# A change to a kernel

A Trainium2 kernel in raw Bass. Each change is traced through the code before it is run; then its result is given, and at the end why.

## The inputs

From the reference program:

~~~python
kernel_name = 'mk_dlrm_tower_d1_rec_r8_87a5d5'
~~~

The reference program's inputs, by name, type and shape:

~~~text
dense_ctx: float32 [2048, 16]
ids: int32 [2048, 32]
tbl_0: float32 [1250, 64]
tbl_1: float32 [1250, 64]
tbl_2: float32 [1250, 64]
tbl_3: float32 [12500, 64]
tbl_4: float32 [125000, 64]
tbl_5: float32 [1250, 64]
tbl_6: float32 [125000, 64]
tbl_7: float32 [1000, 64]
tbl_8: float32 [1000, 64]
tbl_9: float32 [1000, 64]
tbl_10: float32 [125000, 64]
tbl_11: float32 [1000, 64]
tbl_12: float32 [1000, 64]
tbl_13: float32 [1250, 64]
tbl_14: float32 [1250, 64]
tbl_15: float32 [1000, 64]
tbl_16: float32 [1250, 64]
tbl_17: float32 [1000, 64]
tbl_18: float32 [1000, 64]
tbl_19: float32 [12500, 64]
tbl_20: float32 [1000, 64]
tbl_21: float32 [1250, 64]
tbl_22: float32 [1000, 64]
tbl_23: float32 [1250, 64]
tbl_24: float32 [1000, 64]
tbl_25: float32 [1000, 64]
tbl_26: float32 [12500, 64]
tbl_27: float32 [1000, 64]
tbl_28: float32 [1000, 64]
tbl_29: float32 [1250, 64]
tbl_30: float32 [1250, 64]
tbl_31: float32 [1250, 64]
W_top1: float32 [512, 512]
b_top1: float32 [512]
W_top2: float32 [512, 256]
b_top2: float32 [256]
W_top3: float32 [256, 1]
~~~

## The kernel

This version passes the check below.

~~~python
from contextlib import ExitStack
from itertools import chain, islice
import concourse.bass as bass
from concourse import mybir
F32 = mybir.dt.float32
F32R = mybir.dt.float32r
F16 = mybir.dt.float16
I32 = mybir.dt.int32
ALU = mybir.AluOpType
ACT = mybir.ActivationFunctionType
BATCH, FIELDS, DIM, CTX = 2048, 32, 64, 16
P = 128
UNIT = 2 * P
UNITS = BATCH // UNIT
SELECTED = [7, 8, 9, 11, 12, 15, 17, 18, 20, 22, 24, 25]
GATHERED = [f for f in range(FIELDS) if f not in SELECTED]
N_SEL, N_GAT = len(SELECTED), len(GATHERED)
KROWS = 125
PARTS = 2
RING = 4
SEL_BANK = 2
STAGES = N_SEL // SEL_BANK
GAT_BANK = 4
Q = 4
CH = FIELDS // Q
ROUNDS = 2
PER_ROUND = 32 // ROUNDS
H1, H2 = 512, 256
J1, J2 = H1 // P, H2 // P
def grouped(fields, size):
    return [fields[i:i + size] for i in range(0, len(fields), size)]
def runs(fields):
    out, i = [], 0
    while i < len(fields):
        k = i + 1
        step = fields[k] - fields[i] if k < len(fields) else 1
        while k < len(fields) and fields[k] - fields[k - 1] == step:
            k += 1
        out.append((i, fields[i], step, k - i))
        i = k
    return out
SEL_GROUPS, GAT_GROUPS = grouped(SELECTED, SEL_BANK), grouped(GATHERED, GAT_BANK)
NS = len(SEL_GROUPS)
NG = len(GAT_GROUPS) + 1
GROUPS = NS + NG
AHEAD = RING // SEL_BANK
assert GROUPS % 2 == 0 or UNITS % 2 == 0
def pair_row(n, m):
    return n * (2 * FIELDS - 1 - n) // 2 + m - n - 1
W1_LOADS = 1 + sum(((n + 1) % CH > 0) + (-(-(n + 1) // CH) < Q) for n in range(FIELDS - 1))
def bank_of(b, g):
    return (b * GROUPS + g) % 2
def dlrm_tower_kernel(nc, dense_ctx, ids, tables, w1, b1, w2, b2, w3, out):
    chunks = [tables[f].shape[0] // KROWS for f in SELECTED]
    first_chunk = [sum(chunks[:i]) for i in range(N_SEL)]
    most = max(chunks)
    stage_chunks = [(first_chunk[SEL_BANK * g], sum(chunks[SEL_BANK * g:SEL_BANK * (g + 1)])) for g in range(STAGES)]
    with ExitStack() as ctx:
        def sb(name, shape, dt):
            return ctx.enter_context(nc.sbuf_tensor(name, shape, dt))
        def psum(name, shape, dt):
            return ctx.enter_context(nc.psum_tensor(name, shape, dt))
        def sem(name):
            return ctx.enter_context(nc.semaphore(name))
        ident = sb("ident", [P, P], F32)
        row_ids = {c: sb(f"row_ids{c}", [P, c], F32) for c in sorted(set(chunks))}
        ids_sel = sb("ids_sel", [P, BATCH // P, N_SEL], F32)
        ids_t = sb("ids_t", [N_SEL, BATCH], F16)
        ids_unit = [sb(f"ids_unit{b}", [P, 2, FIELDS], I32) for b in range(2)]
        ctx_unit = [sb(f"ctx_unit{b}", [P, 2, 32], F32) for b in range(2)]
        ids_wide = [sb(f"ids_wide{b}", [P, N_SEL, UNIT], F16) for b in range(2)]
        tabs = sb("tabs", [KROWS, sum(chunks), PARTS, DIM], F32R)
        onehot = [sb(f"onehot{r}", [KROWS, most, UNIT], F32R) for r in range(RING)]
        rows0 = sb("rows0", [P, N_GAT, 2, DIM], F32)
        rows1_prods = sb("rows1_prods", [P, N_GAT * 2 * DIM + CH * UNIT], F32)
        rows = [rows0[:], rows1_prods[:, 0:N_GAT * 2 * DIM].rearrange("p (k h d) -> p k h d", k=N_GAT, h=2)]
        prods = rows1_prods[:, N_GAT * 2 * DIM:].rearrange("p (c s) -> p c s", c=CH)
        moved = [sb(f"moved{b}", [P, SEL_BANK, P], F32) for b in range(2)]
        vecs = sb("vecs", [P, P, FIELDS], F32)
        prods_hi = sb("prods_hi", [P, CH, UNIT], F32R)
        prods_lo = sb("prods_lo", [P, CH, UNIT], F32R)
        w1_hi = sb("w1_hi", [P, CH, H1], F32R)
        w1_lo = sb("w1_lo", [P, CH, H1], F32R)
        w2_sb = sb("w2_sb", [P, J1, H2], F32)
        w3_sb = sb("w3_sb", [P, J2], F32)
        b1_sb = sb("b1_sb", [P, J1], F32)
        b2_sb = sb("b2_sb", [P, J2], F32)
        h1 = sb("h1", [P, J1, UNIT], F32)
        h2_ids = sb("h2_ids", [P, 4 * UNIT], F32)
        h2 = h2_ids[:, 0:J2 * UNIT].rearrange("p (j s) -> p j s", j=J2)
        ids_all = h2_ids[:, J2 * UNIT:].bitcast(I32).rearrange("p (t f) -> p t f", f=FIELDS)
        y = [sb(f"y{b}", [1, UNIT], F32) for b in range(2)]
        w1_stage = rows1_prods[:, 0:CH * H1].rearrange("p (c j) -> p c j", c=CH)
        stage = [h1[0:KROWS].rearrange("p j s -> p (j s)").rearrange("p (k d) -> p k d", d=DIM),
                 h2_ids[0:KROWS].rearrange("p (k d) -> p k d", d=DIM)]
        assert max(k for _, k in stage_chunks) * DIM <= J1 * UNIT
        vecs_ps = psum("vecs_ps", [P, 2, 512], F32)
        prods_ps = psum("prods_ps", [P, ROUNDS, 2, PER_ROUND, FIELDS], F32)
        h1_ps = psum("h1_ps", [P, J1, UNIT], F32)
        h2_ps = prods_ps[:, 0, 0, :, :].rearrange("p i m -> p (i m)").rearrange("p (j s) -> p j s", j=J2)
        y_ps = prods_ps[0:1, 0, 1, 0:UNIT // FIELDS, :].rearrange("p i m -> p (i m)")
        idt_ps = prods_ps[0:N_SEL].rearrange("p r h i m -> p (r h i m)")
        def sel_bank(bank):
            return vecs_ps[:, bank, :].rearrange("p (k h s) -> p k h s", k=SEL_BANK, h=2)
        def gat_bank(bank):
            return vecs_ps[:, bank, :].rearrange("p (k s) -> p k s", k=GAT_BANK)
        def of_round(t, r):
            return t.rearrange("p c (x i) -> p c x i", i=32)[:, :, :, PER_ROUND * r:PER_ROUND * (r + 1)]
        ids_scratch = nc.dram_tensor("ids_scratch", (N_SEL, BATCH), F16, kind="Internal").ap()
        ids_all_in = sem("ids_all_in")
        ids_in = [sem(f"ids_in{b}") for b in range(2)]
        ctx_in = [sem(f"ctx_in{b}") for b in range(2)]
        wide_in = [sem(f"wide_in{b}") for b in range(2)]
        stage_in = [sem(f"stage_in{b}") for b in range(2)]
        scratch_out = sem("scratch_out")
        w1_in = sem("w1_in")
        w_in = sem("w_in")
        rows_in = [sem(f"rows_in{b}") for b in range(2)]
        y_out = [sem(f"y_out{b}") for b in range(2)]
        ident_zero = sem("ident_zero")
        ident_ready = sem("ident_ready")
        row_ids_ready = sem("row_ids_ready")
        w1_zero = sem("w1_zero")
        ctx_zero = sem("ctx_zero")
        ids_float = sem("ids_float")
        ids_turned = sem("ids_turned")
        ids_t_ready = sem("ids_t_ready")
        tabs_hi_ready = sem("tabs_hi_ready")
        tabs_ready = sem("tabs_ready")
        w1_hi_ready = sem("w1_hi_ready")
        w1_ready = sem("w1_ready")
        onehot_ready = sem("onehot_ready")
        first_used = sem("first_used")
        group_full = sem("group_full")
        moved_ready = sem("moved_ready")
        sel_emptied = sem("sel_emptied")
        gat_emptied = sem("gat_emptied")
        gram_full = sem("gram_full")
        prods_step = sem("prods_step")
        hi_ready = sem("hi_ready")
        lo_ready = sem("lo_ready")
        h1_full = sem("h1_full")
        h1_ready = sem("h1_ready")
        h2_full = sem("h2_full")
        h2_ready = sem("h2_ready")
        y_full = sem("y_full")
        y_free = sem("y_free")
        y_ready = sem("y_ready")
        passed = {e: sem(f"passed_{e}") for e in ("pe", "pool", "sp")}
        block = ctx.enter_context(nc.Block())
        @block.sync
        def _(sp):
            def load_unit(n, b):
                sp.dma_start(ids_unit[b][:], ids[bass.ds(n * UNIT, UNIT), :].rearrange("(h p) f -> p h f", p=P))\
                  .then_inc(ids_in[b], 16)
                sp.dma_start(ctx_unit[b][:, :, 0:CTX],
                             dense_ctx[bass.ds(n * UNIT, UNIT), :].rearrange("(h p) f -> p h f", p=P))\
                  .then_inc(ctx_in[b], 16)
            def load_wide(n, b):
                sp.dma_start(ids_wide[b][:], ids_scratch[:, bass.ds(n * UNIT, UNIT)].partition_broadcast(P))\
                  .then_inc(wide_in[b], 16)
            def load_w1(n):
                q = (n + 1) // CH
                m = n + 1
                if m % CH:
                    sp.dma_start(w1_stage[32 * q + n:32 * q + n + 1, m - CH * q:CH, :],
                                 w1[pair_row(n, m):pair_row(n, m) + CH * (q + 1) - m, :]
                                 .rearrange("(a k) j -> a k j", a=1)).then_inc(w1_in, 16)
                    q += 1
                if q < Q:
                    m = CH * q
                    sp.dma_start(w1_stage[32 * q + n:P:32, :, :],
                                 w1[pair_row(n, m):pair_row(n, m) + CH * (Q - q), :]
                                 .rearrange("(q k) j -> q k j", k=CH)).then_inc(w1_in, 16)
            sp.sem_inc(y_free, 2)
            sp.dma_start(ids_all, ids.rearrange("(t p) f -> p t f", p=P)).then_inc(ids_all_in, 16)
            sp.wait_ge(ctx_zero, 2)
            load_unit(0, 0)
            sp.wait_ge(w1_zero, 1)
            sp.dma_start(w1_stage[0:CTX, 0, :], w1[FIELDS * (FIELDS - 1) // 2:, :]).then_inc(w1_in, 16)
            for n in range(FIELDS - 1):
                load_w1(n)
            sp.wait_ge(scratch_out, 16)
            load_wide(1, 1)
            load_unit(1, 1)
            sp.dma_start(b1_sb[:], b1.rearrange("(c p) -> p c", p=P), allow_slow_non_contiguous=True)\
              .then_inc(w_in, 16)
            sp.dma_start(b2_sb[:], b2.rearrange("(c p) -> p c", p=P), allow_slow_non_contiguous=True)\
              .then_inc(w_in, 16)
            sp.dma_start(w3_sb[:], w3.rearrange("(c p) a -> p (c a)", p=P), allow_slow_non_contiguous=True)\
              .then_inc(w_in, 16)
            sp.dma_start(w2_sb[:], w2.rearrange("(c p) j -> p c j", p=P)).then_inc(w_in, 16)
            def load_next(n, i, b):
                sp.wait_ge(rows_in[b], 16 * 2 * N_GAT * (i + 1))
                sp.sem_inc(passed["sp"], 1)
                sp.wait_ge(group_full, GROUPS * (n + 2))
                sp.sem_inc(passed["sp"], 1)
                load_unit(n + 2, b)
                sp.wait_ge(onehot_ready, N_SEL * (n + 1))
                sp.sem_inc(passed["sp"], 1)
                load_wide(n + 2, b)
            def store(n, i, b):
                sp.wait_ge(y_ready, n + 2)
                sp.sem_inc(passed["sp"], 1)
                sp.dma_start(out[bass.ds(n * UNIT, UNIT), :].rearrange("s a -> a s"), y[b][:]).then_inc(y_out[b], 16)
                sp.wait_ge(y_out[b], 16 * (i + 1))
                sp.sem_inc(y_free, 1)
            load_next(0, 0, 0)
            with sp.Fori(0, UNITS // 2 - 2) as i:
                load_next(2 * i + 1, i, 1)
                store(2 * i, i, 0)
                load_next(2 * i + 2, i + 1, 0)
                store(2 * i + 1, i, 1)
            load_next(UNITS - 3, UNITS // 2 - 2, 1)
            for n in range(UNITS - 4, UNITS):
                store(n, n // 2, n % 2)
        @block.gpsimd
        def _(pool):
            nc.gpsimd.memset(w1_stage, 0.0).then_inc(w1_zero, 1)
            nc.gpsimd.memset(ident[:], 0.0).then_inc(ident_zero, 1)
            pool.wait_ge(ident_zero, 1)
            nc.gpsimd.affine_select(out=ident[:], in_=ident[:], compare_op=ALU.not_equal, fill=1.0, base=0,
                                    pattern=[[-1, P]], channel_multiplier=1).then_inc(ident_ready, 1)
            for c, t in row_ids.items():
                nc.gpsimd.iota(t[:], pattern=[[1, c]], base=0, channel_multiplier=c,
                               allow_small_or_imprecise_dtypes=True).then_inc(row_ids_ready, 1)
            def gather(i, b):
                pool.wait_ge(ids_in[b], 16 * (i + 1))
                pool.wait_ge(gat_emptied, NG * (2 * i + b + 1))
                pool.sem_inc(passed["pool"], 1)
                for k, f in enumerate(GATHERED):
                    for h in range(2):
                        nc.gpsimd.indirect_dma_start(
                            out=rows[b][:, k, h, :], out_offset=None, in_=tables[f],
                            in_offset=bass.IndirectOffsetOnAxis(ap=ids_unit[b][:, h, f:f + 1], axis=0))\
                          .then_inc(rows_in[b], 16)
            gather(0, 0)
            pool.wait_ge(w1_ready, 1)
            gather(0, 1)
            with pool.Fori(1, UNITS // 2) as i:
                for b in range(2):
                    gather(i, b)
        @block.scalar
        def _(act):
            act.sem_inc(gat_emptied, 2 * NG)
            act.sem_inc(y_ready, 1)
            def gathered(n, b):
                for g, fields in enumerate(GAT_GROUPS):
                    act.wait_ge(group_full, GROUPS * (n + 1) + NS + g + 1)
                    bank = gat_bank(bank_of(b, NS + g))
                    for at, f, step_, count in runs(fields):
                        last = nc.scalar.copy(
                            vecs[:, :, f:f + step_ * (count - 1) + 1:step_].rearrange("p s f -> p f s"),
                            bank[:, at:at + count, :])
                    last.then_inc(gat_emptied, 1)
            def move(n, g, b):
                act.wait_ge(group_full, GROUPS * (n + 1) + g + 1)
                bank = bank_of(b, g)
                nc.scalar.copy(moved[bank][0:DIM], sel_bank(bank)[DIM:P, :, 0, :])
                nc.scalar.copy(moved[bank][DIM:P], sel_bank(bank)[0:DIM, :, 1, :]).then_inc(moved_ready, 1)
            def products(n, r, s):
                if s == 0:
                    act.wait_ge(gram_full, ROUNDS * n + r + 1)
                for q in range(Q):
                    c0 = 1 if q == 0 else 0
                    nc.scalar.copy(
                        of_round(prods[32 * q:32 * q + 32, c0:CH, :], r)
                        .rearrange("p c (h s) i -> p h s i c", h=2)[:, :, s],
                        prods_ps[32 * s:32 * s + 32, r, :, :, CH * q + c0:CH * q + CH])\
                      .then_inc(prods_step, 1)
            def high(n):
                act.wait_ge(prods_step, ROUNDS * Q * Q * (n + 1))
                nc.scalar.copy(prods_hi[:], prods).then_inc(hi_ready, 1)
            def layer1(n, half):
                act.wait_ge(h1_full, 2 * n + half + 1)
                for j in range(2 * half, 2 * half + 2):
                    nc.scalar.activation(h1[:, j, :], h1_ps[:, j, :], ACT.Relu, bias=b1_sb[:, j:j + 1])\
                      .then_inc(h1_ready, 1)
            def layers23(n, b):
                act.wait_ge(h2_full, n + 1)
                for j in range(J2):
                    nc.scalar.activation(h2[:, j, :], h2_ps[:, j, :], ACT.Relu, bias=b2_sb[:, j:j + 1])\
                      .then_inc(h2_ready, 1)
                act.wait_ge(y_full, n + 1)
                act.wait_ge(y_free, n + 1)
                nc.scalar.copy(y[b][:], y_ps).then_inc(y_ready, 1)
            def vectors(n, b):
                gathered(n, b)
                act.wait_ge(group_full, GROUPS * (n + 2))
                act.wait_ge(lo_ready, n + 1)
                bank = bank_of(b, GROUPS - 1)
                nc.scalar.copy(prods[0:32, 0, :], vecs_ps[0:32, bank, 0:UNIT]).then_inc(gat_emptied, 1)
            def step(n, b, before):
                vectors(n, b)
                for g in range(2):
                    move(n + 1, g, 1 - b)
                for r in range(ROUNDS):
                    for s in range(Q):
                        products(n, r, s)
                if before:
                    layer1(n - 1, 0)
                for g in range(2, NS - 2):
                    move(n + 1, g, 1 - b)
                if before:
                    layer1(n - 1, 1)
                high(n)
                for g in range(NS - 2, NS):
                    move(n + 1, g, 1 - b)
                if before:
                    layers23(n - 1, 1 - b)
            def load_stage(g):
                for k in range(SEL_BANK * g, SEL_BANK * (g + 1)):
                    at = first_chunk[k] - stage_chunks[g][0]
                    act.dma_start(stage[g % 2][:, at:at + chunks[k], :],
                                  tables[SELECTED[k]].rearrange("(p c) d -> p c d", c=chunks[k]))\
                       .then_inc(stage_in[g % 2], 16)
            def high_tables(g):
                act.wait_ge(stage_in[g % 2], 16 * SEL_BANK * (g // 2 + 1))
                c0, k = stage_chunks[g]
                nc.scalar.copy(tabs[:, c0:c0 + k, 0, :], stage[g % 2][:, 0:k, :]).then_inc(tabs_hi_ready, 1)
            load_stage(0)
            act.wait_ge(ids_float, 1)
            load_stage(1)
            act.wait_ge(ids_turned, 1)
            nc.scalar.copy(ids_t[:, BATCH // 2:], idt_ps[:, BATCH // 2:]).then_inc(ids_t_ready, 1)
            act.wait_ge(ids_t_ready, 2)
            act.dma_start(ids_scratch, ids_t[:]).then_inc(scratch_out, 16)
            for g in range(STAGES):
                high_tables(g)
                if g == 0:
                    act.wait_ge(scratch_out, 16)
                    act.dma_start(ids_wide[0][:], ids_scratch[:, 0:UNIT].partition_broadcast(P))\
                       .then_inc(wide_in[0], 16)
                if g >= 1 and g + 1 < STAGES:
                    act.wait_ge(tabs_ready, g)
                    load_stage(g + 1)
                if g >= STAGES // 2:
                    move(0, g - STAGES // 2, 0)
            act.wait_ge(w1_in, 16 * W1_LOADS)
            nc.scalar.copy(w1_hi[:], w1_stage).then_inc(w1_hi_ready, 1)
            act.wait_ge(w_in, 16 * 4)
            for g in range(STAGES - STAGES // 2, NS):
                move(0, g, 0)
            step(0, 0, False)
            with act.Fori(0, UNITS // 2 - 1) as i:
                step(2 * i + 1, 1, True)
                step(2 * i + 2, 0, True)
            for half in range(2):
                layer1(UNITS - 2, half)
            layers23(UNITS - 2, 0)
            vectors(UNITS - 1, 1)
            for r in range(ROUNDS):
                for s in range(Q):
                    products(UNITS - 1, r, s)
            high(UNITS - 1)
            for half in range(2):
                layer1(UNITS - 1, half)
            layers23(UNITS - 1, 1)
        @block.vector
        def _(dve):
            dve.sem_inc(lo_ready, 1)
            for b in range(2):
                nc.vector.memset(ctx_unit[b][:], 0.0).then_inc(ctx_zero, 1)
            dve.wait_ge(ids_all_in, 16)
            for at, f, step_, count in runs(SELECTED):
                last = nc.vector.tensor_copy(ids_sel[:, :, at:at + count],
                                             ids_all[:, :, f:f + step_ * (count - 1) + 1:step_])
            last.then_inc(ids_float, 1)
            def low_tables(g):
                c0, k = stage_chunks[g]
                dve.wait_ge(tabs_hi_ready, g + 1)
                nc.vector.tensor_tensor(tabs[:, c0:c0 + k, 1, :], stage[g % 2][:, 0:k, :],
                                        tabs[:, c0:c0 + k, 0, :].bitcast(F32), ALU.subtract).then_inc(tabs_ready, 1)
            def one_hot(n, k, b):
                before = k - RING if k >= RING else N_SEL - 1 - (N_SEL - 1 - k) % RING
                units, g = (n + 1 if k >= RING else n), before // SEL_BANK
                if before % SEL_BANK == 0:
                    dve.wait_ge(first_used, NS * units + g + 1)
                else:
                    dve.wait_ge(group_full, GROUPS * units + g + 1)
                for c in range(chunks[k]):
                    last = nc.vector.tensor_scalar(onehot[k % RING][:, c, :], ids_wide[b][0:KROWS, k, :],
                                                   row_ids[chunks[k]][0:KROWS, c:c + 1], None, ALU.is_equal)
                last.then_inc(onehot_ready, 1)
            def one_hots(n, ks, b):
                for k in ks:
                    one_hot(n, k, b)
            def add(n, g, b):
                dve.wait_ge(moved_ready, NS * n + g + 1)
                bank = bank_of(b, g)
                (_, f, step_, count), = runs(SEL_GROUPS[g])
                for h in range(2):
                    half = slice(DIM * h, DIM * h + DIM)
                    last = nc.vector.tensor_tensor(
                        vecs[half, :, f:f + step_ * (count - 1) + 1:step_].rearrange("p s f -> p f s"),
                        sel_bank(bank)[half, :, h, :], moved[bank][half], ALU.add)
                last.then_inc(sel_emptied, 1)
            def low(n):
                dve.wait_ge(hi_ready, n + 1)
                nc.vector.tensor_tensor(prods_lo[:], prods, prods_hi[:].bitcast(F32), ALU.subtract)\
                  .then_inc(lo_ready, 1)
            def pair(n, g, b):
                one_hots(n, range(SEL_BANK * g, SEL_BANK * (g + 1)), b)
            def step(n, i1, b):
                dve.wait_ge(wide_in[1 - b], 16 * (i1 + 1))
                for g in range(AHEAD):
                    pair(n + 1, g, 1 - b)
                for g in range(2):
                    pair(n + 1, g + AHEAD, 1 - b)
                dve.wait_ge(gram_full, ROUNDS * (n + 1))
                for g in range(2):
                    add(n + 1, g, 1 - b)
                for g in range(2, NS - AHEAD):
                    pair(n + 1, g + AHEAD, 1 - b)
                    add(n + 1, g, 1 - b)
                low(n)
                for g in range(NS - AHEAD, NS):
                    add(n + 1, g, 1 - b)
            dve.wait_ge(ids_turned, 1)
            nc.vector.tensor_copy(ids_t[:, 0:BATCH // 2], idt_ps[:, 0:BATCH // 2]).then_inc(ids_t_ready, 1)
            for g in range(2):
                low_tables(g)
            dve.wait_ge(row_ids_ready, len(row_ids))
            dve.wait_ge(wide_in[0], 16)
            for g in range(NS):
                pair(0, g, 0)
                if g + 2 < STAGES:
                    low_tables(g + 2)
                if g >= AHEAD:
                    add(0, g - AHEAD, 0)
                if g == NS - 2:
                    dve.wait_ge(w1_hi_ready, 1)
                    nc.vector.tensor_tensor(w1_lo[:], w1_stage, w1_hi[:].bitcast(F32), ALU.subtract)\
                      .then_inc(w1_ready, 1)
            for g in range(NS - AHEAD, NS):
                add(0, g, 0)
            step(0, 0, 0)
            with dve.Fori(0, UNITS // 2 - 1) as i:
                step(2 * i + 1, i + 1, 1)
                step(2 * i + 2, i + 1, 0)
            low(UNITS - 1)
        @block.tensor
        def _(pe):
            pe.sem_inc(first_used, NS)
            pe.sem_inc(group_full, GROUPS)
            def take(products, count=None):
                for _ in islice(products, count):
                    pass
            def select(n, groups, b):
                take(select_steps(n, groups, b))
            def select_steps(n, groups, b):
                for g in groups:
                    if g < 2:
                        pe.wait_ge(gat_emptied, NG * (n + 2) - 1 + g)
                    else:
                        pe.wait_ge(sel_emptied, NS * n + g - 1)
                    for at in range(SEL_BANK):
                        k = SEL_BANK * g + at
                        pe.wait_ge(onehot_ready, N_SEL * n + k + 1)
                        for c in range(chunks[k]):
                            last = nc.tensor.matmul(
                                vecs_ps[:, bank_of(b, g), UNIT * at:UNIT * (at + 1)],
                                tabs[:, first_chunk[k] + c, :, :].rearrange("p a d -> p (a d)"),
                                onehot[k % RING][:, c, :], start=(c == 0), stop=(c == chunks[k] - 1),
                                skip_group_check=True)
                            if c == chunks[k] - 1:
                                last.then_inc(first_used if at < SEL_BANK - 1 else group_full, 1)
                            yield
            def turn(n, i, b, between=(), each=0):
                pe.wait_ge(rows_in[b], 16 * 2 * N_GAT * (i + 1))
                for x in range(NG):
                    if x < 2:
                        pe.wait_ge(sel_emptied, NS * (n + 1) - 1 + x)
                    else:
                        pe.wait_ge(gat_emptied, NG * (n + 2) + x - 1)
                    bank = bank_of(b, NS + x)
                    if x == NG - 1:
                        pe.wait_ge(ctx_in[b], 16 * (i + 1))
                        for h in range(2):
                            last = nc.tensor.transpose(gat_bank(bank)[0:32, h, :], ctx_unit[b][:, h, :], ident[:])
                    else:
                        for at in range(len(GAT_GROUPS[x])):
                            last = nc.tensor.transpose(
                                gat_bank(bank)[:, at, :],
                                rows[b][:, GAT_BANK * x + at, :, :].rearrange("p h d -> p (h d)"), ident[:])
                    last.then_inc(group_full, 1)
                    take(between, each)
            def gram(n, r, outs=0, between=(), each=0):
                if r == 0:
                    pe.wait_ge(gat_emptied, NG * (n + 3))
                    pe.wait_ge(sel_emptied, NS * (n + 1))
                    if not isinstance(n, int) or n > 0:
                        pe.wait_ge(y_ready, outs)
                    pe.sem_inc(passed["pe"], 1)
                for i in range(PER_ROUND):
                    for h in range(2):
                        for s in range(Q):
                            v = vecs[DIM * h:DIM * h + DIM, 32 * s + PER_ROUND * r + i, :]
                            last = nc.tensor.matmul(prods_ps[32 * s:32 * s + 32, r, h, i, :], v, v, start=True, stop=True,
                                                    skip_group_check=True)
                    if i == PER_ROUND - 1:
                        last.then_inc(gram_full, 1)
                    take(between, each)
            def layer1(n, half):
                take(layer1_steps(n, half))
            def layer1_steps(n, half):
                if half == 0:
                    pe.wait_ge(lo_ready, n + 2)
                for j in range(2 * half, 2 * half + 2):
                    block_j = slice(P * j, P * j + P)
                    for c in range(CH):
                        terms = ((w1_hi, prods_hi), (w1_hi, prods_lo), (w1_lo, prods_hi))
                        for t, (w, z) in enumerate(terms):
                            last = nc.tensor.matmul(h1_ps[:, j, :], w[:, c, block_j], z[:, c, :],
                                                    start=(c == 0 and t == 0),
                                                    stop=(c == CH - 1 and t == len(terms) - 1))
                            if j == 2 * half + 1 and c == CH - 1 and t == len(terms) - 1:
                                last.then_inc(h1_full, 1)
                            yield
            def layers23(n, grams):
                pe.wait_ge(prods_step, Q * Q * (ROUNDS * grams - 1))
                for j in range(J1):
                    pe.wait_ge(h1_ready, J1 * n + j + 1)
                    for o in range(J2):
                        last = nc.tensor.matmul(h2_ps[:, o, :], w2_sb[:, j, P * o:P * o + P], h1[:, j, :],
                                                start=(j == 0 and o == 0), stop=(j == J1 - 1), skip_group_check=True)
                last.then_inc(h2_full, 1)
                for o in range(J2):
                    pe.wait_ge(h2_ready, J2 * n + o + 1)
                    last = nc.tensor.matmul(y_ps, w3_sb[:, o:o + 1], h2[:, o, :], start=(o == 0), stop=(o == J2 - 1))
                last.then_inc(y_full, 1)
            pe.wait_ge(ident_ready, 1)
            pe.wait_ge(ids_float, 1)
            for t in range(BATCH // P):
                last = nc.tensor.transpose(idt_ps[:, P * t:P * t + P], ids_sel[:, t, :], ident[:])
            last.then_inc(ids_turned, 1)
            for g in range(NS):
                pe.wait_ge(tabs_ready, g + 1)
                select(0, [g], 0)
            pe.wait_ge(ids_t_ready, 2)
            pe.wait_ge(w1_ready, 1)
            pe.wait_ge(w_in, 16 * 4)
            def step(n, i, b, before):
                layer = chain(*(layer1_steps(n - 1, half) for half in range(2))) if before else iter(())
                turn(n, i, b, layer, 4)
                first = select_steps(n + 1, range(2), 1 - b)
                gram(n, 0, n, first, 2)
                take(first)
                gram(n, 1, n, layer, 3)
                select(n + 1, range(2, NS - 2), 1 - b)
                take(layer)
                select(n + 1, range(NS - 2, NS), 1 - b)
                if before:
                    layers23(n - 1, n + 1)
            step(0, 0, 0, False)
            with pe.Fori(0, UNITS // 2 - 1) as i:
                step(2 * i + 1, i, 1, True)
                step(2 * i + 2, i + 1, 0, True)
            for half in range(2):
                layer1(UNITS - 2, half)
            layers23(UNITS - 2, UNITS - 1)
            turn(UNITS - 1, UNITS // 2 - 1, 1)
            for r in range(ROUNDS):
                gram(UNITS - 1, r, UNITS)
            for half in range(2):
                layer1(UNITS - 1, half)
            layers23(UNITS - 1, UNITS)
_INS = ["dense_ctx", "ids"] + [f"tbl_{f}" for f in range(FIELDS)] + ["W_top1", "b_top1", "W_top2", "b_top2", "W_top3"]
def kernel(**inputs):
    import numpy as _np
    import concourse.bacc as _bacc
    from concourse import mybir as _mybir
    from concourse.bass_utils import run_bass_kernel_spmd as _run
    nc = _bacc.Bacc("TRN2", target_bir_lowering=False, num_devices=1)
    arrays, args = {}, {}
    for name in _INS:
        a = _np.ascontiguousarray(inputs[name])
        arrays[f"in_{name}_dram"] = a
        args[name] = nc.dram_tensor(f"in_{name}_dram", a.shape, _mybir.dt.from_np(a.dtype), kind="ExternalInput").ap()
    out = nc.dram_tensor("out_0_dram", (BATCH, 1), _mybir.dt.float32, kind="ExternalOutput").ap()
    dlrm_tower_kernel(nc, args["dense_ctx"], args["ids"], [args[f"tbl_{f}"] for f in range(FIELDS)], args["W_top1"],
                      args["b_top1"], args["W_top2"], args["b_top2"], args["W_top3"], out)
    r = _run(nc, [arrays], core_ids=[0])
    return r.results[0]["out_0_dram"]
~~~

## The check

Each version is built for the chip and then run in the instruction-level simulator with its race detector on. The run must end, and the outputs must be finite and agree with the reference within bounds. A version can fail by a data race, a semaphore race, a deadlock, NaN or inf, wrong values, a read of memory that it has not written, or a refusal by the build. The simulator fills memory that was never written with NaN and refuses most reads of bytes that still belong to an earlier tile.

## Change 1, to the kernel above

~~~diff
--- before.py
+++ after.py
@@ -106,6 +106,11 @@
             return vecs_ps[:, bank, :].rearrange("p (k s) -> p k s", k=GAT_BANK)
         def of_round(t, r):
             return t.rearrange("p c (x i) -> p c x i", i=32)[:, :, :, PER_ROUND * r:PER_ROUND * (r + 1)]
+        def evacuate(copy, r, s, q):
+            c0 = 1 if q == 0 else 0
+            return copy(of_round(prods[32 * q:32 * q + 32, c0:CH, :], r)
+                        .rearrange("p c (h s) i -> p h s i c", h=2)[:, :, s],
+                        prods_ps[32 * s:32 * s + 32, r, :, :, CH * q + c0:CH * q + CH])
         ids_scratch = nc.dram_tensor("ids_scratch", (N_SEL, BATCH), F16, kind="Internal").ap()
         ids_all_in = sem("ids_all_in")
         ids_in = [sem(f"ids_in{b}") for b in range(2)]
@@ -137,6 +142,7 @@
         gat_emptied = sem("gat_emptied")
         gram_full = sem("gram_full")
         prods_step = sem("prods_step")
+        dve_step = sem("dve_step")
         hi_ready = sem("hi_ready")
         lo_ready = sem("lo_ready")
         h1_full = sem("h1_full")
@@ -262,12 +268,7 @@
                 if s == 0:
                     act.wait_ge(gram_full, ROUNDS * n + r + 1)
                 for q in range(Q):
-                    c0 = 1 if q == 0 else 0
-                    nc.scalar.copy(
-                        of_round(prods[32 * q:32 * q + 32, c0:CH, :], r)
-                        .rearrange("p c (h s) i -> p h s i c", h=2)[:, :, s],
-                        prods_ps[32 * s:32 * s + 32, r, :, :, CH * q + c0:CH * q + CH])\
-                      .then_inc(prods_step, 1)
+                    evacuate(nc.scalar.copy, r, s, q).then_inc(prods_step, 1)
             def high(n):
                 act.wait_ge(prods_step, ROUNDS * Q * Q * (n + 1))
                 nc.scalar.copy(prods_hi[:], prods).then_inc(hi_ready, 1)
@@ -345,14 +346,19 @@
             with act.Fori(0, UNITS // 2 - 1) as i:
                 step(2 * i + 1, 1, True)
                 step(2 * i + 2, 0, True)
+            vectors(UNITS - 1, 1)
+            for s in range(Q):
+                products(UNITS - 1, 0, s)
             for half in range(2):
                 layer1(UNITS - 2, half)
+            act.wait_ge(prods_step, Q * Q * (ROUNDS * UNITS - 1))
+            nc.scalar.copy(of_round(prods_hi, 0), of_round(prods, 0)).then_inc(hi_ready, 1)
+            for s in range(Q // 2):
+                products(UNITS - 1, 1, s)
+            act.wait_ge(prods_step, Q * Q * (ROUNDS * UNITS - 1) + Q * Q // 2)
+            act.wait_ge(dve_step, Q * Q // 2)
+            nc.scalar.copy(of_round(prods_hi, 1), of_round(prods, 1)).then_inc(hi_ready, 1)
             layers23(UNITS - 2, 0)
-            vectors(UNITS - 1, 1)
-            for r in range(ROUNDS):
-                for s in range(Q):
-                    products(UNITS - 1, r, s)
-            high(UNITS - 1)
             for half in range(2):
                 layer1(UNITS - 1, half)
             layers23(UNITS - 1, 1)
@@ -438,7 +444,16 @@
             with dve.Fori(0, UNITS // 2 - 1) as i:
                 step(2 * i + 1, i + 1, 1)
                 step(2 * i + 2, i + 1, 0)
-            low(UNITS - 1)
+            dve.wait_ge(hi_ready, UNITS)
+            nc.vector.tensor_tensor(of_round(prods_lo, 0), of_round(prods, 0), of_round(prods_hi, 0).bitcast(F32),
+                                    ALU.subtract).then_inc(lo_ready, 1)
+            dve.wait_ge(gram_full, ROUNDS * UNITS)
+            for s in range(Q // 2, Q):
+                for q in range(Q):
+                    evacuate(nc.vector.tensor_copy, 1, s, q).then_inc(dve_step, 1)
+            dve.wait_ge(hi_ready, UNITS + 1)
+            nc.vector.tensor_tensor(of_round(prods_lo, 1), of_round(prods, 1), of_round(prods_hi, 1).bitcast(F32),
+                                    ALU.subtract).then_inc(lo_ready, 1)
         @block.tensor
         def _(pe):
             pe.sem_inc(first_used, NS)
@@ -446,8 +461,6 @@
             def take(products, count=None):
                 for _ in islice(products, count):
                     pass
-            def select(n, groups, b):
-                take(select_steps(n, groups, b))
             def select_steps(n, groups, b):
                 for g in groups:
                     if g < 2:
@@ -466,7 +479,7 @@
                             if c == chunks[k] - 1:
                                 last.then_inc(first_used if at < SEL_BANK - 1 else group_full, 1)
                             yield
-            def turn(n, i, b, between=(), each=0):
+            def turn(n, i, b, between, each):
                 pe.wait_ge(rows_in[b], 16 * 2 * N_GAT * (i + 1))
                 for x in range(NG):
                     if x < 2:
@@ -485,12 +498,12 @@
                                 rows[b][:, GAT_BANK * x + at, :, :].rearrange("p h d -> p (h d)"), ident[:])
                     last.then_inc(group_full, 1)
                     take(between, each)
-            def gram(n, r, outs=0, between=(), each=0):
+            def gram(n, r, between, each):
                 if r == 0:
                     pe.wait_ge(gat_emptied, NG * (n + 3))
                     pe.wait_ge(sel_emptied, NS * (n + 1))
                     if not isinstance(n, int) or n > 0:
-                        pe.wait_ge(y_ready, outs)
+                        pe.wait_ge(y_ready, n)
                     pe.sem_inc(passed["pe"], 1)
                 for i in range(PER_ROUND):
                     for h in range(2):
@@ -501,11 +514,9 @@
                     if i == PER_ROUND - 1:
                         last.then_inc(gram_full, 1)
                     take(between, each)
-            def layer1(n, half):
-                take(layer1_steps(n, half))
-            def layer1_steps(n, half):
+            def layer1_steps(n, half, lows=1):
                 if half == 0:
-                    pe.wait_ge(lo_ready, n + 2)
+                    pe.wait_ge(lo_ready, n + 1 + lows)
                 for j in range(2 * half, 2 * half + 2):
                     block_j = slice(P * j, P * j + P)
                     for c in range(CH):
@@ -536,34 +547,34 @@
             last.then_inc(ids_turned, 1)
             for g in range(NS):
                 pe.wait_ge(tabs_ready, g + 1)
-                select(0, [g], 0)
+                take(select_steps(0, [g], 0))
             pe.wait_ge(ids_t_ready, 2)
             pe.wait_ge(w1_ready, 1)
             pe.wait_ge(w_in, 16 * 4)
             def step(n, i, b, before):
-                layer = chain(*(layer1_steps(n - 1, half) for half in range(2))) if before else iter(())
-                turn(n, i, b, layer, 4)
+                layer = layer1_steps(n - 1, 0) if before else iter(())
                 first = select_steps(n + 1, range(2), 1 - b)
-                gram(n, 0, n, first, 2)
-                take(first)
-                gram(n, 1, n, layer, 3)
-                select(n + 1, range(2, NS - 2), 1 - b)
+                turn(n, i, b, layer, 3)
+                gram(n, 0, first, 2)
+                gram(n, 1, layer, 2)
                 take(layer)
-                select(n + 1, range(NS - 2, NS), 1 - b)
+                take(select_steps(n + 1, range(2, NS - 2), 1 - b))
+                if before:
+                    take(layer1_steps(n - 1, 1))
+                take(select_steps(n + 1, range(NS - 2, NS), 1 - b))
                 if before:
                     layers23(n - 1, n + 1)
             step(0, 0, 0, False)
             with pe.Fori(0, UNITS // 2 - 1) as i:
                 step(2 * i + 1, i, 1, True)
                 step(2 * i + 2, i + 1, 0, True)
+            layer = chain(layer1_steps(UNITS - 2, 0), layer1_steps(UNITS - 2, 1))
+            turn(UNITS - 1, UNITS // 2 - 1, 1, layer, 4)
+            gram(UNITS - 1, 0, layer, 3)
+            gram(UNITS - 1, 1, layer, 3)
+            layers23(UNITS - 2, UNITS)
             for half in range(2):
-                layer1(UNITS - 2, half)
-            layers23(UNITS - 2, UNITS - 1)
-            turn(UNITS - 1, UNITS // 2 - 1, 1)
-            for r in range(ROUNDS):
-                gram(UNITS - 1, r, UNITS)
-            for half in range(2):
-                layer1(UNITS - 1, half)
+                take(layer1_steps(UNITS - 1, half, 2))
             layers23(UNITS - 1, UNITS)
 _INS = ["dense_ctx", "ids"] + [f"tbl_{f}" for f in range(FIELDS)] + ["W_top1", "b_top1", "W_top2", "b_top2", "W_top3"]
 def kernel(**inputs):
~~~

### Trace

1. Hunks in order.
- New helper `evacuate(copy, r, s, q)`: the old copy from `prods_ps` to `prods`, with the engine as an argument.
- New semaphore `dve_step`.
- ACT `products` calls the helper.
- ACT tail reordered: unit 7's vectors and round 0 come before `layer1(6)`; `high` is split by round.
- DVE tail: `low(7)` is split by round, and DVE evacuates s = 2, 3 of round 1.
- PE: `select` and `layer1` removed; `gram` waits `y_ready, n`; `layer1_steps` gains `lows`.
- PE `step`: layer 1 half 0 is spread over turn and gram, half 1 comes after selects 2 and 3, and `take(first)` is gone.
- PE tail: layer 1 of unit 6 is interleaved with turn and gram of unit 7, and `layers23(6)` moves after the grams.

2. Constants: NS = 6, NG = 6, GROUPS = 12, UNITS = 8, Q = 4, ROUNDS = 2, PER_ROUND = 16. PSUM: `vecs_ps` has 2 banks, `prods_ps` 4 (two per round) and `h1_ps` 2 (one per half).

3. Can `first` be left unfinished without `take(first)`? `gram(n, 0, first, 2)` takes 16 × 2 = 32 steps. `first` holds the chunks of groups 0 and 1. The line `assert max(k for _, k in stage_chunks) * DIM <= J1 * UNIT` gives k ≤ 1024/64 = 16 per group, so at most 32. Each increment is attached before its `yield`, so the thirty-second step includes it.

4. Layer 1 in `step`: a half is 2 × 8 × 3 = 48 steps. Turn takes 6 × 3 = 18 and gram round 1 asks for 32, more than the 30 left, so `take(layer)` finds nothing left. Half 1 runs after selects 2 and 3. ACT's order is layer1 half 0, moves 2 and 3, layer1 half 1, high, moves 4 and 5. Does a cycle arise? Select 3 waits `sel_emptied` at NS*(n+1)+2, that is add 1, which depends on move 1, issued before layer1 on ACT. Select 4 waits for add 2 and move 2, also ahead of ACT's half 1 wait. PE's half 1 matmuls wait for nothing new. There is no cycle. `high(n)` still follows `h1_full` of half 1, so `prods_hi` is not overwritten early.

5. `h1_ps` reuse in a loop trip: `layers23(n-2)` on PE waits for all four `h1_ready` values before the next trip writes the banks. The halves lie in separate banks, so ACT reading half 0 while PE writes half 1 does not collide.

6. PE tail counts. The chain has 96 steps; turn takes 24 and the two grams 48 each, 120 in all, so the generator ends during gram 1. Half 0 waits `lo_ready` ≥ 6+1+1 = 8: one initial increment and seven lows from units 0 to 6. `h1_full` reaches 14 without PE waiting on ACT's later code.

7. `gram(7)` formerly waited `y_ready` 8 and now waits 7, meaning the outputs of units 0 to 5 were copied. Is unit 6's y overwritten? `layers23(6)` is now issued after both grams, so no unit 6 y exists then. It waits `prods_step` ≥ 16 × 15 = 240, which is 224 from units 0 to 6 plus 16 from round 0 of unit 7. `h2_ps` and `y_ps` lie in the two round 0 banks, which that count shows empty.

8. The last `layers23(7)` has no `y_ready` wait before reusing `h2_ps` and `y_ps`. Could it overwrite unit 6's y? It waits `h1_ready` 29 and up, produced by ACT's `layer1(7)`, issued after `nc.scalar.copy(y[b][:], y_ps)` of unit 6. The Trainium skill's PSUM page states that the ScalarE queue is strict FIFO, and these increments fire on completion; `y_ps` is written later still, after `h2_ready`. ACT's writes to `h1` for unit 7 follow its wait on `h2_full` for unit 6, and those to `h2` follow `y_full`.

9. ACT and DVE tail. ACT: `vectors(7)` waits `lo_ready` 8; round 0 products take `prods_step` to 240; `layer1(6)` waits `h1_full` 13 and 14; round 0 high raises `hi_ready` from 7 to 8. DVE waits 8, subtracts round 0 (`lo_ready` 9), waits `gram_full` 16 and performs 2 × 4 copies (`dve_step` 8). ACT performs s = 0, 1 (`prods_step` 248) and waits 248 and 8, exactly the totals. Round 1 high gives `hi_ready` 9; DVE waits 9 and makes `lo_ready` 10. `layer1_steps(7, 0, 2)` waits 10. Neither side waits on something behind itself.

10. Hazards on `prods_hi` and `prods_lo`: ACT's round 0 write follows its wait for `h1_full` 14, so PE has read unit 6's values. DVE's low follows ACT's `hi_ready`, inheriting that order. DVE reads its own evacuated `prods` only after `hi_ready` 9, which itself waited `dve_step`. The row `prods[0:32, 0, :]` comes from `vectors(7)`, earlier on ACT, and `c0 = 1` keeps the copies off it.

11. Concurrent writes into `prods` round 1: ACT fills column blocks s = 0, 1 and DVE s = 2, 3 of each h, so they are disjoint. DVE's round 0 subtraction reads i 0 to 15 of each block while ACT writes 16 to 31. No byte is shared, though the ranges interleave. `vecs` already has ACT and DVE writing interleaved columns, so byte-exact patterns matter there too.

12. Do ACT and DVE collide in round 1's PSUM banks? ACT reads partitions 0–63 and DVE 64–127 of the same banks. The PSUM page of the Trainium skill reports that accesses to different quadrants of one bank run clean, and collisions are per bank × quadrant. PE is in round 0 or `h1_ps` banks by then; `gram_full` 16 covers its round 1 writes.

13. Legality: DVE reads fp32 PSUM and writes fp32 SBUF at quadrant-aligned starts, with three free dimensions. The round subtractions start both SBUF inputs at partition 0, so the two-quadrant hang does not arise. `of_round(prods_hi, 0)` calls `rearrange` on an unsliced tensor, where older lines slice first; the language describes `tensor.rearrange(...)`, so a build error is possible but not indicated. All calls of the removed PE helpers `select` and `layer1` were replaced.

14. Every count meets its target. The riskiest new access is the DVE evacuation beside ACT's in the same banks, closed by `for s in range(Q // 2, Q)` against `for s in range(Q // 2)`: separate quadrants and columns. A pass is forecast; the residual doubt is the unsliced `rearrange` and a bank check coarser than a quadrant.

Verdict before the run: it passes the check (chance of passing: 83 in 100).

### Result

The version passed the check.

## Why change 1 passed

A near version failed with a data race:

~~~text
RaceCondition: Single-core race (core 0)
WRITE(prods_hi) without proper synchronization with prior op READ(prods_hi) which is PE instruction #3607, but this WRITE is only synchronized with PE instructions through #3585.
Prior Instruction I-3880 :  PE Matmult out=[dt.float32@h1_ps_set+768:[[1024, 128], [1, 256]]] in=[dt.float32r@prods_hi_set:[[2048, 128], [1, 256]], dt.float32r@w1_lo_set+384:[[4096, 128], [1, 128]]] start_tensor_calc=False stop_tensor_calc=False tile_size=(128, 128) tile_position=(0, 0) 
[cut]
~~~

From that version to this one:

~~~diff
--- before.py
+++ after.py
@@ -350,8 +350,8 @@
             for s in range(Q):
                 products(UNITS - 1, 0, s)
-            layer1(UNITS - 2, 0)
+            for half in range(2):
+                layer1(UNITS - 2, half)
             act.wait_ge(prods_step, Q * Q * (ROUNDS * UNITS - 1))
             nc.scalar.copy(of_round(prods_hi, 0), of_round(prods, 0)).then_inc(hi_ready, 1)
-            layer1(UNITS - 2, 1)
             for s in range(Q // 2):
                 products(UNITS - 1, 1, s)
@@ -572,5 +572,5 @@
             turn(UNITS - 1, UNITS // 2 - 1, 1, layer, 4)
             gram(UNITS - 1, 0, layer, 3)
-            gram(UNITS - 1, 1, layer, 2)
+            gram(UNITS - 1, 1, layer, 3)
             layers23(UNITS - 2, UNITS)
             for half in range(2):
~~~

The easiest place to break is ACT's early write of unit 7's high parts into `prods_hi` while PE may still read unit 6's from it. In the passing version the tail runs `layer1(UNITS - 2, half)` for both halves before `nc.scalar.copy(of_round(prods_hi, 0), of_round(prods, 0))`. The second call waits `h1_full` ≥ 2·6 + 1 + 1 = 14, and PE makes that increment on the last matmul of half 1, the last reader of unit 6's `prods_hi`, issued after the last reader of its `prods_lo`. DVE's write of `prods_lo` follows through `hi_ready`.

The near version issued the copy after `layer1(UNITS - 2, 0)` only, so it had waited 13, the end of half 0. Its message fits: a WRITE of `prods_hi` synchronized with PE through #3585, against a READ in #3607. #3585 is not the end of half 0 but the later `gram_full` 15, which ACT had waited for in `products`: from that last matmul of gram round 0 to the printed one the near version issues 3 + 8 + 2 + 8 + 1 = 22 matmuls, and 3607 − 3585 = 22. The printed matmul writes `h1_ps_set+768` with `w1_lo_set+384`, which is j = 3, in half 1. The rule comes from code and message: a write must be ordered after the last reader, here by a wait.

The other differing line, `gram(UNITS - 1, 1, layer, 2)`, only paces PE: 24 + 48 + 32 = 104 steps still cover the 96 of layer 1.

On a chip. No chip run of this version is shown, and a pass in the simulator leaves that open.

The trace in hindsight. The forecast was right. Steps 9 and 10 decided it: the waits for `h1_full` 13 and 14 come before the round 0 high, so PE has finished with unit 6's values. Step 14 ranked the split evacuation as the riskiest access, while the near version broke at `prods_hi`, which step 10 had closed correctly. The recounts hold: 32 steps for `first`, 96 of layer 1 against 120 taken, `prods_step` 240 and 248, `lo_ready` 10. The pass settles two doubts, for the build and the checker: the unsliced `rearrange` is accepted, and ACT and DVE in different quadrants of one bank raise no conflict.

To carry over. When a tail splits a layer into halves and refills its input buffer early, check that the first overwrite waits for the increment of the last half's last matmul, since every half reads the whole input.
